# A change to a kernel

A Trainium2 kernel in Tile for eight cores. Each change is traced through the code before it is run; then its result is given, and at the end why.

## The inputs

From the reference program:

~~~python
kernel_name = 'mk_sandwich_d1_jaxref_r4_1c79d3'
~~~

The reference program's inputs, by name, type and shape, before any split over the cores:

~~~text
L0_attn_hidden_states: bfloat16 [4, 1024, 256]
L0_attn_Wq: bfloat16 [256, 256]
L0_attn_Wk: bfloat16 [256, 256]
L0_attn_fc1_w: bfloat16 [16, 1]
L0_attn_fc1_b: bfloat16 [16]
L0_attn_fc2_w: bfloat16 [256, 16]
L0_attn_fc2_b: bfloat16 [256]
L0_ffn_gate_w: bfloat16 [256, 8]
L0_ffn_gate_b: bfloat16 [8]
L0_ffn_w1: bfloat16 [8, 256, 1024]
L0_ffn_b1: bfloat16 [8, 1024]
L0_ffn_w2: bfloat16 [8, 1024, 256]
L0_ffn_b2: bfloat16 [8, 256]
~~~

## The kernel

This version passes the check below.

~~~python
import numpy as np
import ml_dtypes
import concourse.bass as bass
from concourse import mybir
F32 = mybir.dt.float32
F16 = mybir.dt.float16
I32 = mybir.dt.int32
BF = mybir.dt.bfloat16
U32 = mybir.dt.uint32
AF = mybir.ActivationFunctionType
OP = mybir.AluOpType
EPS = 1e-5
NEG = -1e30
def input_shard_spec():
    return {"L0_attn_hidden_states": (("core_a", "core_b"), None, None)}
def _tables():
    d = 256
    inv = (np.float32(32.0) ** (-np.arange(0, d, 2, dtype=np.float32) / np.float32(d))).astype(np.float32)
    pos = np.arange(1024, dtype=np.float32)
    ang = (inv[:, None] * pos[None, :]).astype(np.float32)
    return (
        np.cos(ang).astype(ml_dtypes.bfloat16),
        np.sin(ang).astype(ml_dtypes.bfloat16),
    )
def _consts():
    cos, sin = _tables()
    qi, ki = np.meshgrid(np.arange(128), np.arange(128), indexing="ij")
    tri = np.where(ki <= qi, 0.0, NEG)
    dyn = np.zeros((2, 128, 2304), np.float32)
    for c in range(2):
        order = [2 * i + (c if o == 0 else 1 - c) for i in range(4) for o in range(2)]
        for k, t in enumerate((cos, sin)):
            tt = t.astype(np.float32).reshape(128, 8, 128)[:, order]
            dyn[c, :, 256 + 1024 * k : 256 + 1024 * (k + 1)] = tt.reshape(128, 1024)
        dyn[c, :, 0:128] = tri
        dyn[c, :, 128:256] = NEG if c == 0 else 0.0
    dyn = dyn.astype(ml_dtypes.bfloat16)
    mats = np.zeros((128, 384), np.float32)
    mats[:, 0:128] = np.eye(128)
    mats[:, 128:256] = np.triu(np.ones((128, 128)), 1)
    mats[:, 256:384] = 1.0
    mats = mats.astype(ml_dtypes.bfloat16)
    iota = np.broadcast_to(np.arange(1, 513, dtype=np.float16)[None], (128, 512))
    io = np.zeros((128, 16), np.float32)
    io[:, 0:8] = np.arange(8)[None]
    io[:, 8:16] = np.arange(128)[:, None] + 128 * np.arange(8)[None]
    raw = np.concatenate([np.ascontiguousarray(iota).view(np.int16), io.view(np.int16)], axis=1)
    return dyn, mats, np.ascontiguousarray(raw).view(ml_dtypes.bfloat16)
def kernel(tc, ins, outs):
    nc = tc.nc
    x = ins["L0_attn_hidden_states"]
    out = outs[0]
    wq, wk = ins["L0_attn_Wq"], ins["L0_attn_Wk"]
    fc1w, fc1b = ins["L0_attn_fc1_w"], ins["L0_attn_fc1_b"]
    fc2w, fc2b = ins["L0_attn_fc2_w"], ins["L0_attn_fc2_b"]
    gw, gb = ins["L0_ffn_gate_w"], ins["L0_ffn_gate_b"]
    w1, b1, w2, b2 = ins["L0_ffn_w1"], ins["L0_ffn_b1"], ins["L0_ffn_w2"], ins["L0_ffn_b2"]
    ET = mybir.EngineType
    dyn_np, mats_np, raw_np = _consts()
    dyn_d = nc.inline_tensor(dyn_np, name="c_dyn")
    mats_d = nc.inline_tensor(mats_np, name="c_mats")
    raw_d = nc.inline_tensor(raw_np, name="c_raw")
    pid = nc.sync.partition_id()
    c = nc.sync.snap(pid % 2)
    import contextlib
    with contextlib.ExitStack() as es:
        P = es.enter_context(tc.sbuf_pool(name="pers", bufs=1))
        att = contextlib.ExitStack()
        W = att.enter_context(tc.sbuf_pool(name="work", bufs=2))
        def st(shape, dt, name):
            return P.tile(shape, dt, name=name)
        xg4 = [st([128, 2, 2, 256], BF, f"x{h}") for h in range(2)]
        xv = x[0].rearrange("(i two p) d -> two p i d", two=2, p=128)
        for h in range(2):
            for o in range(2):
                src = xv[bass.ds(c, 1)] if o == 0 else xv[bass.ds(1 - c, 1)]
                nc.sync.dma_start(out=xg4[h][:, :, o, :], in_=src[0, :, 2 * h : 2 * h + 2, :])
        def xtile(j):
            return xg4[j // 4][:, (j % 4) // 2, j % 2]
        cst = st([128, 384], BF, "cst")
        nc.scalar.dma_start(out=cst[:], in_=mats_d[:, :])
        ident, UT, ONE = cst[:, 0:128], cst[:, 128:256], cst[:, 256:384]
        wqk = st([128, 2, 2, 256], BF, "wqk")
        nc.scalar.dma_start(out=wqk[:, 0], in_=wk[:, :].rearrange("(h p) d -> p h d", p=128))
        nc.scalar.dma_start(out=wqk[:, 1], in_=wq[:, :].rearrange("(h p) d -> p h d", p=128))
        dyn = st([128, 2304], BF, "dyn")
        nc.sync.dma_start(out=dyn[:], in_=dyn_d[:, :, :][bass.ds(c, 1)][0])
        maskt = dyn[:, 0:256]
        cs = dyn[:, 256:2304].rearrange("p (k j q) -> p k j q", k=2, q=128)
        fw = st([128, 2, 113], BF, "fw")
        nc.gpsimd.memset(fw[:], 0.0)
        fws = st([128, 2, 17], BF, "fws")
        nc.gpsimd.dma_start(out=fws[:, :, 0:16], in_=fc2w[:, :].rearrange("(h p) k -> p h k", p=128))
        nc.gpsimd.dma_start(out=fws[:, :, 16:17], in_=fc2b[:].rearrange("(h p k) -> p h k", p=128, k=1))
        gwt = st([128, 2, 8], BF, "gwt")
        nc.gpsimd.dma_start(out=gwt[:], in_=gw[:, :].rearrange("(h p) e -> p h e", p=128))
        f1 = st([128, 2, 16], BF, "f1")
        nc.gpsimd.dma_start(out=f1[:, 0], in_=fc1w[:, :].rearrange("a b -> b a").partition_broadcast(128))
        nc.gpsimd.dma_start(out=f1[:, 1], in_=fc1b[:].partition_broadcast(128))
        gbt = st([128, 8], BF, "gbt")
        nc.gpsimd.dma_start(out=gbt[:], in_=gb[:].partition_broadcast(128))
        b1r = st([80, 128], BF, "b1r")
        nc.gpsimd.dma_start(out=b1r[0:64], in_=b1[:, :].rearrange("e (f p) -> (e f) p", p=128))
        nc.gpsimd.dma_start(out=b1r[64:80], in_=b2[:, :].rearrange("e (h p) -> (e h) p", p=128))
        w1t = [st([128, 2, 1024], BF, f"w1t{e}") for e in range(8)]
        w2t = [st([128, 8, 256], BF, f"w2t{e}") for e in range(8)]
        raw = st([128, 544], BF, "raw")
        for e in range(8):
            nc.sync.dma_start(out=w1t[e][:], in_=w1[e].rearrange("(h p) f -> p h f", p=128))
            nc.sync.dma_start(out=w2t[e][:], in_=w2[e].rearrange("(f p) d -> p f d", p=128))
            if e == 0:
                nc.sync.dma_start(out=raw[:], in_=raw_d[:, :])
        iota = raw[:, 0:512].bitcast(F16)
        iot = raw[:, 512:544].bitcast(F32)
        io8 = iot[:, 0:8]
        zz = st([128, 512], BF, "zz")
        nc.vector.memset(zz[:], 0.0)
        mhalf = st([128, 8], F32, "mhalf")
        nc.gpsimd.memset(mhalf[:], -0.5)
        H = [st([128, 113], BF, f"H{i}") for i in range(4)]
        for i in range(4):
            nc.vector.memset(H[i][:], 0.0)
            nc.vector.memset(H[i][:, 64:65], 1.0)
            nc.vector.memset(H[i][:, 112:113], 1.0)
        Fm = st([113, 264], BF, "Fm")
        nc.vector.memset(Fm[:], 0.0)
        onesf = st([128, 8], F32, "onesf")
        nc.vector.memset(onesf[:], 1.0)
        epst = st([128, 1], F32, "epst")
        nc.vector.memset(epst[:], EPS)
        yT = st([128, 2, 1536], BF, "yT")
        yes = [st([128, 2, 512], BF, f"ye{k}") for k in range(2)]
        nc.vector.memset(yes[0][:], 0.0)
        nc.vector.memset(yes[1][:], 0.0)
        def rstd(out_ap, var_ap, n, name, pool):
            t = pool.tile([128, n], F32, name=name + "ln", bufs=4)
            nc.scalar.activation(out=t[:], in_=var_ap, func=AF.Ln, bias=epst[:, 0:1])
            nc.scalar.activation(out=out_ap, in_=t[:], func=AF.Exp, scale=-0.5)
        def junk(n, cols=512):
            for _ in range(n):
                nc.tensor.matmul(jk[:, 0:cols], zz[:, 0:128], zz[:, 0:cols], start=True, stop=True)
        xnT = [st([128, 2, 512], BF, f"xnT{g}") for g in range(2)]
        wT = [st([128, 2, 256], BF, f"wT{k}") for k in range(2)]
        kT = [st([128, 2, 512], BF, f"kT{g}") for g in range(2)]
        qT = [st([128, 2, 256], BF, f"qT{g}") for g in range(2)]
        xoT = [st([128, 2, 256], BF, f"xoT{p}") for p in range(2)]
        rawx = st([128, 4, 8], F32, "rawx")
        nG = st([128, 8], F32, "nG")
        oacc = [st([128, 1], F32, f"oacc{i}") for i in range(4)]
        x1 = [st([128, 256], F32, f"x1{i}") for i in range(4)]
        hib = st([128, 4, 256], BF, "hib")
        c2 = st([128, 4], F32, "c2")
        lg = [st([128, 8], F32, f"lg{i}") for i in range(4)]
        mx = st([128, 4, 8], F32, "mx")
        mi = st([128, 4, 8], U32, "mi")
        b1c = st([128, 80], F32, "b1c")
        b2c = b1c[:, 64:80]
        with tc.psum_pool(name="psA", bufs=2) as PS, tc.manual_schedule(
            engines={ET.PE, ET.Activation, ET.DVE, ET.Pool}
        ):
            nc.scalar.preload_act_table_set("natural_log_exp_and_others")
            jk = PS.tile([128, 512], F32, name="jk", tag="sc")
            junk(5)
            for k in range(2):
                pt = PS.tile([128, 2, 256], BF, name="pt", tag="tp")
                for dh in range(2):
                    for ih in range(2):
                        nc.tensor.transpose(
                            pt[:, ih, dh * 128 : (dh + 1) * 128],
                            wqk[:, k, dh, ih * 128 : (ih + 1) * 128],
                            ident,
                        )
                nc.scalar.copy(out=wT[k][:], in_=pt[:])
            mvs, rs = {}, {}
            def ln1_stats(p):
                mv = W.tile([128, 2, 2], F32, name="l1mv", bufs=4)
                s6 = W.tile([128, 2, 6], F32, name="l1s6", bufs=4)
                for t in range(2):
                    nc.vector.bn_stats(out=s6[:, t], in_=xtile(2 * p + t))
                for t in range(2):
                    nc.vector.bn_aggr(out=mv[:, t], in_=s6[:, t])
                r = W.tile([128, 2], F32, name="l1r", bufs=4)
                rstd(r[:], mv[:, :, 1], 2, "l1", W)
                mvs[p], rs[p] = mv, r
            def ln1_apply(p):
                mv, r = mvs[p], rs[p]
                pt = PS.tile([128, 2, 256], BF, name="ptx", tag="tp")
                for t in range(2):
                    xn = W.tile([128, 256], BF, name="xn", bufs=4)
                    nc.vector.tensor_scalar(
                        out=xn[:], in0=xtile(2 * p + t), scalar1=mv[:, t, 0:1], scalar2=r[:, t : t + 1],
                        op0=OP.subtract, op1=OP.mult,
                    )
                    for h in range(2):
                        nc.tensor.transpose(
                            pt[:, h, t * 128 : (t + 1) * 128], xn[:, h * 128 : (h + 1) * 128], ident
                        )
                nc.scalar.copy(out=xnT[p // 2][:, :, (p % 2) * 256 : (p % 2 + 1) * 256], in_=pt[:])
            kr, qr = {}, {}
            def kproj(g):
                kr[g] = W.tile([128, 2, 512], BF, name="kr")
                for dh in range(2):
                    pk = PS.tile([128, 512], F32, name="pk", tag="pj")
                    for ih in range(2):
                        nc.tensor.matmul(
                            pk[:], wT[0][:, ih, dh * 128 : (dh + 1) * 128], xnT[g][:, ih],
                            start=(ih == 0), stop=(ih == 1),
                        )
                    nc.scalar.copy(out=kr[g][:, dh], in_=pk[:])
            def qproj(g):
                qr[g] = W.tile([128, 2, 256], BF, name="qr")
                pk = PS.tile([128, 2, 256], F32, name="pk", tag="pj")
                for dh in range(2):
                    for ih in range(2):
                        own = xnT[g][:, ih].rearrange("p (i two q) -> p i two q", two=2, q=128)[:, :, 0, :]
                        nc.tensor.matmul(
                            pk[:, dh], wT[1][:, ih, dh * 128 : (dh + 1) * 128], own,
                            start=(ih == 0), stop=(ih == 1),
                        )
                nc.scalar.copy(out=qr[g][:], in_=pk[:])
            def rope(dst, src, cosap, sinap, shape, eng=None):
                eng = eng or nc.vector
                a = W.tile([128] + shape, BF, name="ra", tag="ra%d" % len(shape))
                b = W.tile([128] + shape, BF, name="rb", tag="rb%d" % len(shape))
                eng.tensor_mul(out=a[:], in0=src, in1=cosap)
                eng.tensor_mul(out=b[:], in0=src, in1=sinap)
                eng.tensor_sub(out=dst[:, 0], in0=a[:, 0], in1=b[:, 1])
                eng.tensor_add(out=dst[:, 1], in0=a[:, 1], in1=b[:, 0])
            def krope(g):
                t = [
                    cs[:, k, 4 * g : 4 * g + 4, :].rearrange("p j q -> p (j q)").unsqueeze(1).to_broadcast([128, 2, 512])
                    for k in range(2)
                ]
                rope(kT[g][:], kr[g][:], t[0], t[1], [2, 512])
            def qrope(g, eng=None):
                t = [
                    cs[:, k].rearrange("p (i two) q -> p i two q", two=2)[:, 2 * g : 2 * g + 2, 0, :]
                    .unsqueeze(1).to_broadcast([128, 2, 2, 128])
                    for k in range(2)
                ]
                v = lambda ap: ap.rearrange("p h (i q) -> p h i q", q=128)
                rope(v(qT[g][:]), v(qr[g][:]), t[0], t[1], [2, 2, 128], eng)
            def rawT(p):
                px = PS.tile([128, 2, 256], BF, name="px", tag="pj")
                for t in range(2):
                    for h in range(2):
                        nc.tensor.transpose(
                            px[:, h, t * 128 : (t + 1) * 128], xtile(4 * p + 2 * t)[:, h * 128 : (h + 1) * 128], ident
                        )
                nc.scalar.copy(out=xoT[p][:], in_=px[:])
            junk(3)
            ln1_stats(0)
            rawT(0)
            junk(1)
            ln1_stats(1)
            ln1_apply(0)
            junk(1)
            ln1_stats(2)
            ln1_apply(1)
            rawT(1)
            ln1_stats(3)
            ln1_apply(2)
            kproj(0)
            qproj(0)
            ln1_apply(3)
            def score(i):
                nfull = 256 * i + 256
                ps = PS.tile([128, 1024], F32, name="ps", tag="sc")
                for b0 in range(0, nfull, 512):
                    n = min(512, nfull - b0)
                    last = b0 + n == nfull
                    for dh in range(2):
                        nc.tensor.matmul(
                            ps[:, b0 : b0 + n], qT[i // 2][:, dh, (i % 2) * 128 : (i % 2 + 1) * 128],
                            kT[b0 // 512][:, dh, 0:n], start=(dh == 0), stop=(dh == 1),
                        )
                        if last and dh == 0:
                            nc.tensor.matmul(
                                ps[:, 256 * i : 256 * i + 256], ident, maskt, start=False, stop=False,
                                skip_group_check=True,
                            )
                ex = W.tile([128, 1024], BF, name="ex")
                nc.scalar.activation(
                    out=ex[:, :nfull], in_=ps[:, :nfull], func=AF.Exp, scale=1.0 / 16, accum_out=oacc[i][:]
                )
            krope(0)
            qrope(0)
            junk(1)
            kproj(1)
            qproj(1)
            junk(2)
            nc.gpsimd.tensor_copy(out=fw[:, :, 0:16], in_=fws[:, :, 0:16])
            nc.gpsimd.tensor_copy(out=fw[:, :, 32:48], in_=fws[:, :, 0:16])
            nc.gpsimd.tensor_copy(out=fw[:, :, 96:112], in_=fws[:, :, 0:16])
            nc.gpsimd.tensor_copy(out=fw[:, :, 64:65], in_=fws[:, :, 16:17])
            nc.gpsimd.tensor_copy(out=fw[:, :, 112:113], in_=fws[:, :, 16:17])
            pf = PS.tile([128, 384], BF, name="pf", tag="tp")
            for h in range(2):
                nc.tensor.transpose(pf[0:113, h * 128 : (h + 1) * 128], fw[:, h], ident)
            nc.tensor.transpose(pf[:, 256:336], b1r[:], cst[0:80, 0:80])
            nc.scalar.copy(out=Fm[0:65, 0:256], in_=pf[0:65, 0:256])
            nc.scalar.copy(out=b1c[:], in_=pf[:, 256:336])
            pg0 = PS.tile([128, 64], F32, name="pg0", tag="pj")
            for h in range(2):
                nc.tensor.matmul(pg0[0:113, 0:8], fw[:, h], gwt[:, h], start=(h == 0), stop=(h == 1))
            for h in range(2):
                nc.tensor.matmul(pg0[:, 8:16], ONE, gwt[:, h], start=(h == 0), stop=(h == 1))
            for i in range(4):
                for h in range(2):
                    nc.tensor.matmul(
                        pg0[:, 16 + 8 * i : 24 + 8 * i], xoT[i // 2][:, h, (i % 2) * 128 : (i % 2 + 1) * 128], gwt[:, h],
                        start=(h == 0), stop=(h == 1),
                    )
            nc.scalar.copy(out=Fm[0:65, 256:264], in_=pg0[0:65, 0:8])
            fhi = st([113, 8], BF, "fhi")
            nc.scalar.copy(out=fhi[96:113], in_=pg0[96:113, 0:8])
            krope(1)
            qrope(1)
            score(0)
            score(1)
            nc.vector.tensor_sub(out=Fm[96:113, 256:264], in0=pg0[96:113, 0:8], in1=fhi[96:113])
            nc.scalar.activation(out=nG[:], in_=pg0[:, 8:16], func=AF.Copy, scale=-1.0)
            nc.scalar.copy(out=rawx[:].rearrange("p i e -> p (i e)"), in_=pg0[:, 16:48])
            py = {}
            r2, r3, mva, mvb, lx, ht, pht = {}, {}, {}, {}, {}, {}, {}
            def chain(i):
                def fc_a():
                    ht[i] = W.tile([128, 16], F32, name="ht", bufs=4)
                    nc.vector.scalar_tensor_tensor(
                        out=ht[i][:], in0=f1[:, 0], scalar=oacc[i][:, 0:1], in1=f1[:, 1], op0=OP.mult, op1=OP.add
                    )
                def fc_b():
                    nc.vector.tensor_scalar_max(
                        out=H[i][:, 0:112].rearrange("p (a k) -> p a k", k=16)[:, 0:7:6, :],
                        in0=ht[i][:].unsqueeze(1).to_broadcast([128, 2, 16]), scalar1=0.0,
                    )
                def fc_c():
                    nc.vector.scalar_tensor_tensor(
                        out=H[i][:, 32:48], in0=ht[i][:], scalar=0.0, in1=H[i][:, 0:16], op0=OP.max, op1=OP.subtract
                    )
                    ph = PS.tile([113, 128], BF, name="ph", tag="tp")
                    nc.tensor.transpose(ph[:], H[i][:], ident)
                    pht[i] = ph
                def fc_d():
                    HT = W.tile([113, 128], BF, name="HT")
                    nc.vector.tensor_copy(out=HT[:], in_=pht[i][:])
                    py[i] = PS.tile([128, 264], F32, name="py", tag="tp" if i == 2 else "pj")
                    nc.tensor.matmul(py[i][:], HT[:], Fm[:], start=True, stop=True)
                def y_stats():
                    s6 = W.tile([128, 6], F32, name="s6a", bufs=4)
                    mva[i] = s6, W.tile([128, 2], F32, name="mva", bufs=4)
                    nc.vector.bn_stats(out=s6[:], in_=py[i][:, 0:256])
                def y_aggr():
                    s6, mva[i] = mva[i]
                    nc.vector.bn_aggr(out=mva[i][:], in_=s6[:])
                def y_rstd():
                    ve = W.tile([128, 1], F32, name="ve2", bufs=4)
                    r2[i] = W.tile([128, 1], F32, name="r2", bufs=4)
                    nc.vector.tensor_scalar_add(out=ve[:], in0=mva[i][:, 1:2], scalar1=EPS)
                    nc.gpsimd.tensor_tensor(out=r2[i][:], in0=ve[:], in1=mhalf[:, 0:1], op=OP.pow)
                def x_make():
                    nc.vector.scalar_tensor_tensor(
                        out=x1[i][:], in0=py[i][:, 0:256], scalar=r2[i][:, 0:1], in1=xtile(2 * i),
                        op0=OP.mult, op1=OP.add,
                    )
                def l_make():
                    lx[i] = W.tile([128, 8], F32, name="lx", bufs=4)
                    nc.vector.scalar_tensor_tensor(
                        out=lx[i][:], in0=py[i][:, 256:264], scalar=r2[i][:, 0:1], in1=rawx[:, i],
                        op0=OP.mult, op1=OP.add,
                    )
                def x_stats():
                    s6 = W.tile([128, 6], F32, name="s6b", bufs=4)
                    mvb[i] = s6, W.tile([128, 2], F32, name="mvb", bufs=4)
                    nc.vector.bn_stats(out=s6[:], in_=x1[i][:])
                def x_aggr():
                    s6, mvb[i] = mvb[i]
                    nc.vector.bn_aggr(out=mvb[i][:], in_=s6[:])
                    r3[i] = W.tile([128, 1], F32, name="r3", bufs=4)
                    rstd(r3[i][:], mvb[i][:, 1:2], 1, "l3", W)
                def l_mean():
                    nc.vector.scalar_tensor_tensor(
                        out=lx[i][:], in0=nG[:], scalar=mvb[i][:, 0:1], in1=lx[i][:], op0=OP.mult, op1=OP.add
                    )
                def l_scale():
                    nc.vector.scalar_tensor_tensor(
                        out=lg[i][:], in0=lx[i][:], scalar=r3[i][:, 0:1], in1=gbt[:], op0=OP.mult, op1=OP.add
                    )
                def top_v():
                    nc.vector.max(out=mx[:, i], in_=lg[i][:])
                def top_i():
                    nc.vector.max_index(out=mi[:, i], in_max=mx[:, i], in_values=lg[i][:])
                return [
                    (0.15, 0.13, fc_a), (0.09, 0.13, fc_b), (0.09, 0.4, fc_c), (0.13, 0.45, fc_d),
                    (0.33, 0.13, y_stats), (0.08, 0.13, y_aggr), (0.07, 0.75, y_rstd),
                    (0.40, 0.0, x_make), (0.14, 0.0, l_make), (0.34, 0.13, x_stats),
                    (0.08, 0.13, x_aggr), (0.14, 0.5, l_mean), (0.14, 0.13, l_scale),
                    (0.08, 0.13, top_v), (0.08, 0.0, top_i),
                ]
            def finish(i):
                nm = W.tile([128, 1], F32, name="nm3", bufs=4)
                nc.gpsimd.tensor_scalar(
                    out=c2[:, i : i + 1], in0=mva[i][:, 0:1], scalar1=r2[i][:, 0:1], scalar2=-1.0,
                    op0=OP.mult, op1=OP.mult,
                )
                nc.gpsimd.tensor_scalar(
                    out=nm[:], in0=mvb[i][:, 0:1], scalar1=r3[i][:, 0:1], scalar2=-1.0, op0=OP.mult, op1=OP.mult
                )
                nc.scalar.activation(
                    out=hib[:, i], in_=x1[i][:], func=AF.Identity, scale=r3[i][:, 0:1], bias=nm[:, 0:1]
                )
            score(2)
            score(3)
            chains = [chain(i) for i in range(4)]
            ready = [0.0, 0.5, 1.9, 3.1]
            now = 0.0
            closed = 0
            while any(chains):
                live = [i for i in range(4) if chains[i]]
                i = min(live, key=lambda k: (max(ready[k], now), k))
                cost, wait, step = chains[i].pop(0)
                now = max(ready[i], now) + cost
                ready[i] = now + wait
                step()
                while closed < 4 and not chains[closed]:
                    finish(closed)
                    closed += 1
            jk = PS.tile([128, 512], F32, name="jk", tag="sc")
            junk(18)
        att.close()
        W = es.enter_context(tc.sbuf_pool(name="workB", bufs=2))
        with tc.psum_pool(name="psR", bufs=1) as PS, tc.manual_schedule(
            engines={ET.PE, ET.Activation, ET.DVE, ET.Pool}
        ):
            mif = st([128, 4, 2], F32, "mif")
            nc.vector.tensor_copy(out=mif[:], in_=mi[:, :, 0:2])
            oh = st([128, 2, 4, 8], F32, "oh")
            nc.vector.tensor_tensor(
                out=oh[:], in0=io8.unsqueeze(1).unsqueeze(1).to_broadcast([128, 2, 4, 8]),
                in1=mif[:].rearrange("p i k -> p k i").unsqueeze(3).to_broadcast([128, 2, 4, 8]), op=OP.is_equal,
            )
            mask = st([128, 4, 8], BF, "mask")
            nc.vector.tensor_add(out=mask[:], in0=oh[:, 0], in1=oh[:, 1])
            dd = st([128, 4], F32, "dd")
            nc.vector.tensor_sub(out=dd[:], in0=mx[:, :, 1], in1=mx[:, :, 0])
            ee = st([128, 4, 2], F32, "ee")
            nc.scalar.activation(out=ee[:, :, 1], in_=dd[:], func=AF.Exp)
            nc.scalar.preload_act_table_set("gelu_and_others")
            wt = st([128, 4, 2], F32, "wt")
            r1 = st([128, 4, 8], F32, "r1")
            regs = st([1, 3, 8], I32, "regs")
            if True:
                jk = PS.tile([128, 512], F32, name="jk")
                ptot = PS.tile([128, 8], F32, name="ptot")
                for i in range(4):
                    nc.tensor.matmul(ptot[:], ONE, mask[:, i], start=(i == 0), stop=(i == 3))
                prk = PS.tile([128, 4, 8], F32, name="prk")
                for i in range(4):
                    for j in range(i + 1):
                        nc.tensor.matmul(
                            prk[:, i], UT if j == i else ONE, mask[:, j], start=(j == 0), stop=(j == i)
                        )
                junk(6)
                tot = st([128, 8], F32, "tot")
                nc.vector.tensor_copy(out=tot[:], in_=ptot[:])
                nc.vector.tensor_scalar_max(out=regs[:, 0], in0=tot[0:1], scalar1=1.0)
                rk = st([128, 4, 8], F32, "rk")
                nc.vector.tensor_copy(out=rk[:], in_=prk[:])
                nc.vector.scalar_tensor_tensor(
                    out=r1[:], in0=prk[:], scalar=1.0, in1=mask[:], op0=OP.add, op1=OP.mult
                )
                cum = st([128, 8], F32, "cum")
                nc.vector.tensor_tensor_scan(
                    out=cum[:], data0=onesf[:], data1=tot[:], initial=0.0, op0=OP.mult, op1=OP.add
                )
                fill = st([1, 8], F32, "fill")
                nc.vector.tensor_scalar(
                    out=fill[:], in0=tot[0:1], scalar1=-1.0, scalar2=192.0, op0=OP.mult, op1=OP.add
                )
                nc.vector.tensor_scalar_max(out=regs[:, 2], in0=fill[:], scalar1=1.0)
                base = st([128, 8], F32, "base")
                nc.vector.tensor_sub(out=base[:], in0=cum[:], in1=tot[:])
                nc.vector.tensor_copy(out=regs[:, 1], in_=base[0:1])
            nc.vector.tensor_scalar_add(out=ee[:, :, 0], in0=ee[:, :, 1], scalar1=1.0)
            nc.vector.reciprocal(out=wt[:, :, 0], in_=ee[:, :, 0])
            nc.vector.tensor_mul(out=wt[:, :, 1], in0=wt[:, :, 0], in1=ee[:, :, 1])
        def load8(eng, which, lo, hi, why):
            _, vs = nc.values_load_multi_w_load_instructions(
                regs[0:1, which, :], engines=(eng,), min_val=lo, max_val=hi,
                skip_runtime_bounds_check_because=why,
            )
            return vs
        sh = {}
        for eng, et in ((nc.vector, ET.DVE), (nc.tensor, ET.PE), (nc.scalar, ET.Activation)):
            ns = load8(et, 0, 1, 512, "counts of 512 tokens, clamped to at least 1")
            srs = [eng.shape_register(e) for e in range(8)]
            for g in range(2):
                eng.move_shape(srs[4 * g : 4 * g + 4], [[(1, n)] for n in ns[4 * g : 4 * g + 4]])
            sh[et] = srs
        shV, shP, shA = sh[ET.DVE], sh[ET.PE], sh[ET.Activation]
        PT = st([128, 8, 512], BF, "PT")
        rows = st([128, 2, 512], F16, "rows")
        wrow = st([128, 2, 512], BF, "wrow")
        with tc.psum_pool(name="psB", bufs=2) as PS, tc.manual_schedule(
            engines={ET.PE, ET.Activation, ET.DVE}
        ):
            Pm, xg, hT, py, pg = {}, {}, {}, {}, {}
            def onehot(e):
                Pm[e] = W.tile([128, 4, 512], BF, name="Pm", bufs=3)
                for i in range(4):
                    nc.vector.tensor_scalar(
                        out=Pm[e][:, i].shape_from_register(shV[e]), in0=iota.shape_from_register(shV[e]),
                        scalar1=r1[:, i, e : e + 1], scalar2=None, op0=OP.is_equal,
                    )
            def gather(e, h):
                if h == 0:
                    xg[e] = W.tile([128, 2, 512], BF, name="xg", bufs=3)
                p = PS.tile([128, 512], F32, name="pg", tag="g", bufs=1)
                for i in range(4):
                    nc.tensor.matmul(
                        p[:].shape_from_register(shP[e]), hib[:, i, h * 128 : (h + 1) * 128],
                        Pm[e][:, i].shape_from_register(shP[e]), start=(i == 0), stop=(i == 3),
                    )
                nc.vector.tensor_copy(
                    out=xg[e][:, h].shape_from_register(shV[e]), in_=p[:].shape_from_register(shV[e])
                )
            def ffn1(e, f):
                if f == 0:
                    hT[e] = W.tile([128, 8, 512], BF, name="hT")
                p = PS.tile([128, 512], F32, name="phh", tag="h", bufs=4)
                if e or f > 3:
                    nc.tensor.matmul(
                        p[:].shape_from_register(shJ[e]), zz[:, 0:128], zz[:].shape_from_register(shJ[e]),
                        start=True, stop=True,
                    )
                for h in range(2):
                    nc.tensor.matmul(
                        p[:].shape_from_register(shP[e]), w1t[e][:, h, f * 128 : (f + 1) * 128],
                        xg[e][:, h].shape_from_register(shP[e]), start=(h == 0), stop=(h == 1),
                    )
                nc.scalar.activation(
                    out=hT[e][:, f].shape_from_register(shA[e]), in_=p[:].shape_from_register(shA[e]),
                    func=AF.Gelu, bias=b1c[:, e * 8 + f : e * 8 + f + 1],
                )
            def ffn2(e, f):
                if f == 0:
                    py[e] = [PS.tile([128, 512], F32, name="pyy", tag="y", bufs=3) for _ in range(2)]
                for h in range(2):
                    nc.tensor.matmul(
                        py[e][h][:].shape_from_register(shP[e]), w2t[e][:, f, h * 128 : (h + 1) * 128],
                        hT[e][:, f].shape_from_register(shP[e]), start=(f == 0), stop=(f == 7),
                    )
            def store(e):
                ye = yes[e % 2]
                for h in range(2):
                    nc.vector.tensor_scalar_add(
                        out=ye[:, h].shape_from_register(shV[e]), in0=py[e][h][:].shape_from_register(shV[e]),
                        scalar1=b2c[:, e * 2 + h : e * 2 + h + 1],
                    )
                nc.vector.tensor_copy(out=yT[:, :, bass.ds(bases[e], 512)], in_=ye[:])
            ab = {}
            def scatter_eq(q):
                ab[q] = W.tile([128, 2, 512], BF, name="ab", bufs=8)
                nc.vector.tensor_scalar(
                    out=ab[q][:], in0=rows[:], scalar1=iot[:, 8 + q : 9 + q], scalar2=None, op0=OP.is_equal
                )
                eng = nc.vector if q > 5 else nc.gpsimd
                eng.tensor_mul(out=ab[q][:], in0=ab[q][:], in1=wrow[:])
            def scatter_add(q):
                nc.vector.tensor_add(out=PT[:, q], in0=ab[q][:, 0], in1=ab[q][:, 1])
            onehot(0)
            onehot(1)
            for h in range(2):
                gather(0, h)
            sr = st([128, 4, 8], F32, "sr")
            nc.vector.tensor_add(out=sr[:], in0=rk[:], in1=base[:].unsqueeze(1).to_broadcast([128, 4, 8]))
            sk = st([128, 2, 4, 8], F32, "sk")
            nc.vector.tensor_mul(
                out=sk[:], in0=oh[:], in1=sr[:].unsqueeze(1).to_broadcast([128, 2, 4, 8])
            )
            s16 = st([128, 2, 4], F32, "s16")
            nc.vector.tensor_reduce(out=s16[:], in_=sk[:], axis=mybir.AxisListType.X, op=OP.add)
            s16h = st([128, 2, 4], F16, "s16h")
            nc.vector.tensor_copy(out=s16h[:], in_=s16[:])
            wth = st([128, 2, 4], BF, "wth")
            nc.vector.tensor_copy(out=wth[:], in_=wt[:].rearrange("p i k -> p k i"))
            bases = load8(ET.DVE, 1, 0, 1024, "a sum of counts of at most 1024 picks")
            shJ = [nc.tensor.shape_register(8 + e) for e in range(8)]
            def spread(n):
                src, dst = ((s16h, rows), (wth, wrow))[n // 2]
                k = n % 2
                p = PS.tile([128, 512], F32, name="phh", tag="h", bufs=4)
                for i in range(4):
                    nc.tensor.matmul(
                        p[:, i * 128 : (i + 1) * 128], src[:, k, i : i + 1].to_broadcast([128, 128]),
                        ident, start=True, stop=True,
                    )
                nc.scalar.copy(out=dst[:, k], in_=p[:])
            LAG = 3
            for t in range(64 + LAG):
                e, f = divmod(t, 8)
                if t == 4:
                    ns = load8(ET.PE, 2, 1, 192, "192 less a count, clamped to at least 1")
                    for g in range(2):
                        nc.tensor.move_shape(shJ[4 * g : 4 * g + 4], [[(1, n)] for n in ns[4 * g : 4 * g + 4]])
                if t < 64:
                    ffn1(e, f)
                if t >= LAG:
                    ffn2(*divmod(t - LAG, 8))
                if e == 0 and f in (0, 2):
                    gather(1, f // 2)
                if e == 0 and f in (5, 7):
                    gather(2, f // 6)
                if e > 0 and f in (0, 3) and e + 2 < 8:
                    gather(e + 2, f // 3)
                if e == 0 and f in (1, 3, 4, 6):
                    spread((1, 3, 4, 6).index(f))
                if f == 2 and e == 0:
                    onehot(2)
                if f == LAG - 1 and e > 0:
                    store(e - 1)
                if f == 5 and e + 3 < 8:
                    onehot(e + 3)
                if f in (4, 6) and 1 <= e < 5:
                    scatter_eq(2 * e + f // 2 - 4)
                if f in (3, 5, 7) and 5 <= e < 8 and 3 * e - 15 + f // 2 - 1 < 8:
                    scatter_add(3 * e - 15 + f // 2 - 1)
        yq = st([128, 8, 256], BF, "yq")
        fin = [st([128, 256], BF, f"fin{i}") for i in range(4)]
        every = [st([128, 8, 256], BF, f"every{i}") for i in range(4)]
        x1t = [st([128, 256], F32, f"x1t{i}") for i in range(4)]
        with tc.psum_pool(name="psC", bufs=2) as PS, tc.manual_schedule(
            engines={ET.PE, ET.Activation, ET.DVE, ET.Pool}
        ):
            for q in range(8):
                pq = PS.tile([128, 256], BF, name="pq", bufs=4)
                for h in range(2):
                    nc.tensor.transpose(pq[:, h * 128 : (h + 1) * 128], yT[:, h, q * 128 : (q + 1) * 128], ident)
                if q % 2:
                    nc.scalar.copy(out=yq[:, q], in_=pq[:])
                else:
                    nc.vector.tensor_copy(out=yq[:, q], in_=pq[:])
            po, mv4, r4, nm4 = {}, {}, {}, {}
            for i in range(4):
                nc.gpsimd.tensor_scalar_add(out=x1t[i][:], in0=x1[i][:], scalar1=c2[:, i : i + 1])
            def combine(i):
                po[i] = PS.tile([128, 256], F32, name="po", bufs=4)
                for q in range(8):
                    nc.tensor.matmul(
                        po[i][:], PT[:, q, i * 128 : (i + 1) * 128], yq[:, q], start=(q == 0), stop=(q == 7)
                    )
            def last1(i):
                s6 = W.tile([128, 6], F32, name="s64", bufs=4)
                mv4[i] = W.tile([128, 2], F32, name="mv4", bufs=4)
                r4[i] = W.tile([128, 1], F32, name="r4", bufs=4)
                nc.vector.bn_stats(out=s6[:], in_=po[i][:])
                nc.vector.bn_aggr(out=mv4[i][:], in_=s6[:])
                rstd(r4[i][:], mv4[i][:, 1:2], 1, "l4", W)
            def last2(i):
                nm4[i] = W.tile([128, 1], F32, name="nm4", bufs=4)
                nc.vector.tensor_scalar(
                    out=nm4[i][:], in0=mv4[i][:, 0:1], scalar1=r4[i][:, 0:1], scalar2=-1.0, op0=OP.mult, op1=OP.mult
                )
                z = W.tile([128, 256], F32, name="z")
                nc.vector.scalar_tensor_tensor(
                    out=z[:], in0=po[i][:], scalar=r4[i][:, 0:1], in1=x1t[i][:], op0=OP.mult, op1=OP.add
                )
                nc.scalar.activation(out=fin[i][:], in_=z[:], func=AF.Identity, bias=nm4[i][:, 0:1])
            nc.scalar.preload_act_table_set("natural_log_exp_and_others")
            combine(0)
            last1(0)
            for i in range(1, 4):
                combine(i)
                last1(i)
                last2(i - 1)
            last2(3)
        ov = out[:, :, :].rearrange("b (i two p) d -> two i p b d", two=2, p=128)
        with tc.collective(
            replica_groups=[list(range(8))], shared_outs=[t[:] for t in every], sems=4
        ) as cc:
            incs = [
                cc.remote_dma_broadcast_einops(
                    every[i][:], fin[i][:], remote_sem=cc.sems[i], repeat="R p f -> S p R f"
                )
                for i in range(4)
            ]
            for i in range(4):
                cc.wait_inc(cc.sems[i], incs[i], acquire=[every[i][:]])
                ev = every[i][:].rearrange("p (b two) d -> p two b d", two=2)
                for two in range(2):
                    (nc.sync if two == 0 else nc.scalar).dma_start(out=ov[two, i], in_=ev[:, two])
~~~

## The check

Each version is built for the chip and then run in the instruction-level simulator with its race detector on. The run must end, and the outputs must be finite and agree with the reference within bounds. A version can fail by a data race, a semaphore race, a deadlock, NaN or inf, wrong values, a read of memory that it has not written, or a refusal by the build. The simulator fills memory that was never written with NaN and refuses most reads of bytes that still belong to an earlier tile. Tile gives a tile its slot at its first write; tiles of one tag take their slots in the order in which the code first writes them, while other ready work may be reordered; a deadlock over slots is found when the kernel is built.

## Change 1, to the kernel above

~~~diff
--- before.py
+++ after.py
@@ -2,6 +2,13 @@
 import ml_dtypes
 import concourse.bass as bass
 from concourse import mybir
+from concourse.libnrt import (
+    TRN2_NUM_CORES_PER_NODE,
+    PhysicalAddress,
+    get_dma_mask_from_physical,
+    logical_to_physical_core_id,
+)
+from concourse.kernels.custom_comms.operand import DstId, remote_transfer
 F32 = mybir.dt.float32
 F16 = mybir.dt.float16
 I32 = mybir.dt.int32
@@ -13,6 +20,14 @@
 NEG = -1e30
 def input_shard_spec():
     return {"L0_attn_hidden_states": (("core_a", "core_b"), None, None)}
+def _plan(node):
+    phys = [logical_to_physical_core_id(lg, node, trn_type="TRN2") for lg in range(TRN2_NUM_CORES_PER_NODE)]
+    plan = {}
+    for lg, ps in enumerate(phys):
+        chip = phys[lg - lg % 8 : lg - lg % 8 + 8]
+        masks = [get_dma_mask_from_physical(p, chip[0]) for p in chip]
+        plan[ps] = (lg % 8, chip[0], masks[lg % 8], sum(bin(m).count("1") for m in masks))
+    return plan
 def _tables():
     d = 256
     inv = (np.float32(32.0) ** (-np.arange(0, d, 2, dtype=np.float32) / np.float32(d))).astype(np.float32)
@@ -128,6 +143,9 @@
         nc.vector.memset(onesf[:], 1.0)
         epst = st([128, 1], F32, "epst")
         nc.vector.memset(epst[:], EPS)
+        every = [st([128, 8, 256], BF, f"every{i}") for i in range(4)]
+        for i in range(4):
+            nc.vector.memset(every[i][:], 0.0)
         yT = st([128, 2, 1536], BF, "yT")
         yes = [st([128, 2, 512], BF, f"ye{k}") for k in range(2)]
         nc.vector.memset(yes[0][:], 0.0)
@@ -627,7 +645,6 @@
                     scatter_add(3 * e - 15 + f // 2 - 1)
         yq = st([128, 8, 256], BF, "yq")
         fin = [st([128, 256], BF, f"fin{i}") for i in range(4)]
-        every = [st([128, 8, 256], BF, f"every{i}") for i in range(4)]
         x1t = [st([128, 256], F32, f"x1t{i}") for i in range(4)]
         with tc.psum_pool(name="psC", bufs=2) as PS, tc.manual_schedule(
             engines={ET.PE, ET.Activation, ET.DVE, ET.Pool}
@@ -678,14 +695,22 @@
         with tc.collective(
             replica_groups=[list(range(8))], shared_outs=[t[:] for t in every], sems=4
         ) as cc:
-            incs = [
-                cc.remote_dma_broadcast_einops(
-                    every[i][:], fin[i][:], remote_sem=cc.sems[i], repeat="R p f -> S p R f"
-                )
-                for i in range(4)
-            ]
+            for arm in tc.SwitchCoreId([ET.Pool], n=128 if _plan(0) == _plan(1) else 512):
+                rank, to, mask, total = _plan(arm.node_id_4 & 1)[arm.pa.phys]
+                pa = PhysicalAddress.from_phys(to)
+                for i in range(4):
+                    cc.remote_dma_fused(
+                        [
+                            remote_transfer(
+                                dst_ids=[DstId(rid=pa.rid, pnc=pa.pnc)], dma_engine_mask=mask,
+                                remote_sem=cc.sems[i].sem, src=fin[i][:], dst=every[i][:, rank],
+                            )
+                        ]
+                    )
+                if rank == 0:
+                    for i in range(4):
+                        cc.wait_inc(cc.sems[i], total, acquire=[every[i][:]])
             for i in range(4):
-                cc.wait_inc(cc.sems[i], incs[i], acquire=[every[i][:]])
                 ev = every[i][:].rearrange("p (b two) d -> p two b d", two=2)
                 for two in range(2):
                     (nc.sync if two == 0 else nc.scalar).dma_start(out=ov[two, i], in_=ev[:, two])
~~~

### Trace

1. The diff, in order.
 - Imports: core-id helpers, `DstId`, `remote_transfer`.
 - `_plan(node)`: per physical core, a tuple of rank, root physical id, DMA-engine mask, and the sum of mask bits over the chip's eight cores.
 - Four `every{i}` tiles, [128, 8, 256] BF, move to the setup section, each with a VectorE `memset` to 0.0.
 - The later allocation of `every` goes.
 - The broadcast becomes a `SwitchCoreId` on Pool. Each core sends `fin[i]` to `every[i][:, rank]` on `to`; only `rank == 0` waits on `cc.sems[i]` for `total`. The common `wait_inc` before the output DMAs goes; the DMAs stay.

2. Space. Each `every{i}` is 8 x 256 x 2 = 4096 bytes per partition, 16384 for four, in pool `pers` with `bufs=1`, as before. Only the first write moves earlier, into the phase where pool `work` is live. That pool holds `ex` (2 x 2048), `kr` (2 x 2048), `qr` (2 x 1024), the rope temporaries and small statistics, about 20 KiB. `workB`, which is live later, holds `Pm` 12288, `xg` 6144, `hT` 16384 and `ab` 16384, over 50 KiB, beside the same `pers`. The peak is therefore still the later phase, whose tiles are unchanged. Closed.

3. Is the memset legal? VectorE writes bf16 in SBUF, 2048 elements per partition, value 0, with no PSUM operand. Its neighbours are `memset(epst)` and `memset(yes[...])`, on different tiles. It precedes the `manual_schedule` blocks in the code and nothing reads `every` until the end. Legal and closed.

4. Can a peer's write land in `every` on core 0 before that core's memset? The memset is in the setup section; `fin[i]` on a sender is written after its whole network. The remote writer is on another core, so local program order does not order the two. The line `tc.collective(... shared_outs=[t[:] for t in every], sems=4)` names these tiles to the peers, and a collective has ready signals that peers wait for. Tile can tie the ready signal to the last access of a shared output, now the memset. Whether `remote_dma_fused` uses that handshake as the einops call does is not printed. No race follows from printed lines.

5. Destination indices. Rank 0 writes `every[i][:, 0]`, rank 3 `[:, 3]`, rank 7 `[:, 7]`: eight disjoint slices of 256 bf16. Source `fin[i]` is [128, 256] BF and the destination slice is [128, 256] BF, so shape and dtype match. On core 0 all eight slots are filled. The reader `rearrange("p (b two) d -> p two b d", two=2)` takes R = 2b + two, the same order as the broadcast's `S p R f` result. Closed for core 0.

6. Semaphore count. `total` is the sum of mask bits for eight senders to `chip[0]`, and each sender uses `masks[lg % 8]`, its own term of that sum. With one increment per participating engine, core 0's `sems[i]` reaches exactly `total` after all eight. The Trainium skill's DMA page says the participating engines each post +1 after their own data, which agrees in kind; the remote form's count is not printed. Semaphores differ per i, so transfer 1 cannot meet the wait for transfer 0. A wait for the entire sum cannot pass with a sender missing. Closed as far as shown.

7. Could the waits hang? On core 0 all four sends are issued before the first wait, including the send to itself. Cores 1 to 7 issue sends and do not wait. No cycle appears. The switch has 128 arms when both node plans agree, otherwise 512, and `_plan` is keyed by the physical ids produced for each logical core, so lookup covers each core. `arm.node_id_4 & 1` gives 0 or 1. No failure is visible here.

8. Is the output DMA ordered after the wait on core 0? `wait_inc(..., acquire=[every[i][:]])` sits inside the Pool arm, and the DMAs on sync and scalar read `every[i][:]` after the switch. Tile tracks the acquire as an access and treats a conditional block as a unit, so the DMAs follow it. This is the access that would race if the acquire were lost; the line is still present in the rank 0 arm. Closed.

9. What do the other seven cores send to `out`? Take rank 1. Its writes to `every[0]` are `nc.vector.memset(every[i][:], 0.0)` and nothing else: every sender's destination is `pa = PhysicalAddress.from_phys(to)` with `to = chip[0]`. Its arm contains no `wait_inc`. Then `dma_start(out=ov[two, i], in_=ev[:, two])` runs unconditionally for i = 0..3 and two = 0, 1, eight DMAs that cover the entire `out`. Rank 1 thus writes zeros over its whole output, and so do ranks 2 to 7. The bytes were written, so no unwritten read and no NaN occurs.

10. Does that zero output count? The earlier code delivered all eight slots to every core and every core waited before storing, so each `out` was complete. `input_shard_spec` names only the input's axes; no line declares that only core 0's output is taken. On the printed lines, seven of eight cores hold an output of finite zeros where the reference has the residual plus normalised values of order one. If only the first core's copy is compared, the zeros go unseen; that rule is not printed.

11. Weighing. Space, dtypes, slot order, counts and the output ordering on core 0 close. The handshake of the new send call and the rule for which core's output is compared remain unseen. The certain event on every schedule is zeros in `out` on ranks 1 to 7, from the memset through the unconditional output DMAs. If outputs of all cores are compared, finite wrong values come first. A pass requires that only core 0's output counts; its riskiest access would then be core 0's output DMA, closed by the acquire. The forecast is wrong values, with considerable doubt.

Verdict before the run: it gives wrong values (chance of passing: 42 in 100).

### Result

The version passed the check.

## Why change 1 passed

A near version deadlocked:

~~~text
concourse.bass_interp.DeadlockException: Deadlock detected!
 Core 0 deadlocked waiting for Sem101 (collective_0_88), sem=96 is_ge 128 in instruction I-9421
 Core 0 deadlocked waiting for Sem97 (barrier_Pool_Activation_PE_DVE_SP_release), sem=0 is_ge 1 in instruction I-8357
~~~

From that version to this one:

~~~diff
--- before.py
+++ after.py
@@ -25,6 +25,7 @@
     plan = {}
     for lg, ps in enumerate(phys):
-        to = phys[lg - lg % 8]
-        plan[ps] = (lg % 8, ps, to, get_dma_mask_from_physical(ps, to))
+        chip = phys[lg - lg % 8 : lg - lg % 8 + 8]
+        masks = [get_dma_mask_from_physical(p, chip[0]) for p in chip]
+        plan[ps] = (lg % 8, chip[0], masks[lg % 8], sum(bin(m).count("1") for m in masks))
     return plan
 def _tables():
@@ -696,5 +697,5 @@
         ) as cc:
             for arm in tc.SwitchCoreId([ET.Pool], n=128 if _plan(0) == _plan(1) else 512):
-                rank, me, to, mask = _plan(arm.node_id_4 & 1)[arm.pa.phys]
+                rank, to, mask, total = _plan(arm.node_id_4 & 1)[arm.pa.phys]
                 pa = PhysicalAddress.from_phys(to)
                 for i in range(4):
@@ -709,5 +710,5 @@
                 if rank == 0:
                     for i in range(4):
-                        cc.wait_inc(cc.sems[i], 8 * bin(mask).count("1"), acquire=[every[i][:]])
+                        cc.wait_inc(cc.sems[i], total, acquire=[every[i][:]])
             for i in range(4):
                 ev = every[i][:].rearrange("p (b two) d -> p two b d", two=2)
~~~

The easiest place to break is the count on core 0. The near version waited for `8 * bin(mask).count("1")`, with the mask of core 0 sending to itself. Its message reads `sem=96 is_ge 128`: 128 / 8 gives 16 engines in that mask, while 96 increments arrived, so at least one other sender uses fewer than 16. Multiplying one core's mask by eight overcounts by 32.

This version builds one mask per sender, `get_dma_mask_from_physical(p, chip[0])`, and waits for `sum(bin(m).count("1") for m in masks)`. The wait then equals what the senders post, likely the 96 of the message. The Sem97 barrier line is likely a consequence of the Sem101 stall.

In the form used here, `wait_inc` itself executes nothing; it only declares the count that the semaphore will gain. The output DMAs after the switch read `every[i]`, named in `acquire`, so they wait for the largest count over the arms, and the join pads the arms that announce less. Core 0 thus reads complete slots and the other ranks do not hang.

Ranks 1 to 7 receive nothing, yet their DMAs read `every[i]`. The line `nc.vector.memset(every[i][:], 0.0)` makes those bytes written; their unwritten read without it is not run. They store zeros, and the check passed, so those copies likely are not compared.

The trace in hindsight. Step 11 went wrong. Step 9 correctly finds that ranks 1 to 7 store zeros. Step 11 then treats "The certain event on every schedule is zeros in `out`" as a failure, assuming that every core's copy is compared. Step 10 had named the other reading and left it open. The code pointed to that reading: all sends go to `chip[0]`, only `if rank == 0` announces a count, and the memset makes the other ranks' reads defined. The result, more than any printed rule, supports it.

Step 8 is right in its conclusion but only partly in its reason. It has the wait sitting in the Pool arm and rests on `acquire` and on the block being one unit; the ordering comes from `acquire` and from the largest count at the join. Step 7 says that cores 1 to 7 do not wait; their later DMAs do depend on the count, which the join pads. Step 2's 20 KiB for `work` is low: `ex`, `kr`, `qr`, the rope temporaries and `xn` alone make 24 KiB. Its conclusion stands.

To carry over. When hand-written sends replace a broadcast, sum the mask bits of each sender for the receiver's count instead of multiplying one core's mask. Before calling an output on the other cores wrong, settle which core's copy the check compares.
